# A change to a kernel

A Trainium2 kernel in raw Bass. Each change is traced through the code before it is run; then its result is given, and at the end why.

## The inputs

From the reference program:

~~~python
kernel_name = 'mk_macaron_d2_jaxref_r8_7b9735'
~~~

The reference program's inputs, by name, type and shape:

~~~text
L0_attn_x: float32 [1, 2048, 128]
L0_attn_wq: float32 [128, 128]
L0_attn_bq: float32 [128]
L0_attn_wk: float32 [128, 128]
L0_attn_bk: float32 [128]
L0_attn_wv: float32 [128, 128]
L0_attn_bv: float32 [128]
L0_attn_wo: float32 [128, 128]
L0_attn_bo: float32 [128]
L0_attn_qn_w: float32 [8]
L0_attn_kn_w: float32 [8]
L0_ffn_gate_w: float32 [8, 128]
L0_ffn_gate_b: float32 [8]
L0_ffn_w1: float32 [8, 512, 128]
L0_ffn_b1: float32 [8, 512]
L0_ffn_w2: float32 [8, 128, 512]
L0_ffn_b2: float32 [8, 128]
L1_attn_A_log: float32 [64]
L1_attn_D: float32 [128]
L1_attn_C_re: float32 [128, 64]
L1_attn_C_im: float32 [128, 64]
L1_attn_log_dt: float32 [128]
L1_ffn_norm1_w: float32 [128]
L1_ffn_norm2_w: float32 [128]
L1_ffn_Wq: float32 [128, 128]
L1_ffn_Wdkv: float32 [64, 128]
L1_ffn_Wuk: float32 [128, 64]
L1_ffn_Wuv: float32 [128, 64]
L1_ffn_Wo: float32 [128, 128]
L1_ffn_ln_g: float32 [64]
L1_ffn_ln_b: float32 [64]
L1_ffn_gate_w: float32 [4, 128]
L1_ffn_gate_b: float32 [4]
L1_ffn_W1: float32 [4, 512, 128]
L1_ffn_b1: float32 [4, 512]
L1_ffn_W2: float32 [4, 128, 512]
L1_ffn_b2: float32 [4, 128]
~~~

## The kernel

This version passes the check below. Parts that the changes do not touch are left out, as marked.

~~~python
from contextlib import ExitStack
import concourse.bass as bass
from concourse import mybir
F32 = mybir.dt.float32
BF16 = mybir.dt.bfloat16
U32 = mybir.dt.uint32
ALU = mybir.AluOpType
ACT = mybir.ActivationFunctionType
AX = mybir.AxisListType
P = 128
T = 2048
NT = T // P
# ... lines 13 to 58 left out
def build(nc, ins, out, upto=6):
    with ExitStack() as ctx:
# ... lines 61 to 86 left out
        def take(start, n, dt=F32):
# ... lines 88 to 144 left out
        def keep_warm(bank, n):
            for _ in range(n):
                pe.matmul(psum[:, bank, :].rearrange("p (a k) -> p a k", k=P), identb[:], counts[:].unsqueeze(1).broadcast_to([P, GT, P]),
                          start=True, stop=True)
# ... lines 149 to 272 left out
        def turn_rows_pe(f, src, wait_row, gate=None, n_exp=0, warm=0, ahead=lambda: None, banks=(5, 5)):
# ... lines 274 to 278 left out
            for g in range(NG):
# ... lines 280 to 283 left out
                if g < 2:
                    keep_warm(4, warm >> g)
# ... lines 286 to 387 left out
        def slots_dve(c, k, tiles, done, places, read=None):
# ... lines 389 to 392 left out
            told(dve.tensor_tensor(place, of_i(places), region_start[:, 0:n_exp].unsqueeze(1).broadcast_to([P, n, n_exp]), ALU.add), read)
# ... lines 394 to 463 left out
        def moe_sp(c):
# ... lines 465 to 470 left out
            for s in range(TILES[c]):
# ... lines 472 to 477 left out
                elif q == 0 or s % GT == 0:
# ... lines 479 to 636 left out
        def macaron_ffn(c, f, n, x_ready):
# ... lines 638 to 647 left out
            places = [psum[:, 2 + k, 0:2 * GT * NE0] for k in range(2)]
            def place_half(k):
                place_pe(c, k, halves[k], 2 * GT * k, places[k]).then_inc(place_made, 1)
# ... lines 651 to 658 left out
            else:
                chain(dve.tensor_scalar(region_start[:], order0[:], -float(T), float(NE0 * T), ALU.mult, ALU.add))
                pool.wait_ge(regions_in, 16 * N_FILLS)
                for k in range(2):
# ... lines 663 to 667 left out
                    slots_dve(c, k, halves[k], 2 * GT * k, places[k])
# ... lines 669 to 1031 left out
                        to = psum[PARTS[j], k, 0:4 * NT].rearrange("p (m A r) -> p m r A", A=2, r=2)
                        from_ = by_x(ln_)[PARTS[k], :, :, j].rearrange("p m (r A) -> p m r A", r=2)
                        mm = pe.matmul(to, ident[PARTS[k], PARTS[k]], from_, start=True, stop=True)
                mm.then_inc(f_spread, 1)
            def project_out_pe():
                for g in range(NG):
                    pe.wait_ge(fm_copied, NG * f + g + 1)
                    if g >= 2:
                        pe.wait_ge(f_added, g - 1)
                    for i in group(g):
                        mm = pe.matmul(psum[:, 4 + g % 2, (i % GT) * P:(i % GT + 1) * P], YT[:, i * P:(i + 1) * P], wo0[:],
                                       start=True, stop=True)
                    mm.then_inc(f_projected, 1)
            def project_out_dve():
                dve.wait_ge(f_x, 1)
                for g in range(NG):
                    dve.wait_ge(f_projected, g + 1)
                    dst = X[:, rows_of(g), :]
                    dve.tensor_tensor(dst, psum[:, 4 + g % 2, :].rearrange("p (i d) -> p i d", i=GT), dst, ALU.add).then_inc(f_added, 1)
            fitness_dve()
            fitness_act()
            fitness_pe()
            pool.tensor_tensor(X[:, :, :], X[:, :, :], bo[:].unsqueeze(1).broadcast_to([P, NT, D]), ALU.add).then_inc(f_x, 1)
            turn_rows_pe(f, ACC, lambda i: pe.wait_ge(f_rows, i + 1))
            for g in range(NG):
                act.wait_ge(fm_turned, NG * f + g + 1)
                act.activation(YT[:, cols_of(g)], psum[:, 6 + g % 2, :], ACT.Identity, bias=bias_col).then_inc(fm_copied, 1)
            project_out_pe()
            project_out_dve()
            leave_stage()
        l_scaled, l_rows, l_turned, l_yt, l_lat_made, l_lat = (
            sem(n) for n in ("l_scaled", "l_rows", "l_turned", "l_yt", "l_lat_made", "l_lat"))
        l_var, l_var_root, l_lat_normed, l_lat_turned, l_lat_t, l_kv_made, l_kv_act, l_kv_dve = (
            sem(n) for n in ("l_var", "l_var_root", "l_lat_normed", "l_lat_turned", "l_lat_t", "l_kv_made", "l_kv_act", "l_kv_dve"))
        l_padded, l_rotated, l_part, l_copied, l_keys_turned, l_keys_act, l_keys_dve = (
            sem(n) for n in ("l_padded", "l_rotated", "l_part", "l_copied", "l_keys_turned", "l_keys_act", "l_keys_dve"))
        q_projected, q_raw, q_split = sem("q_projected"), sem("q_raw"), sem("q_split")
        a_put, a_got, a_max_put, a_max_got, a_cut = (sem(n) for n in ("a_put", "a_got", "a_max_put", "a_max_got", "a_cut"))
        a_least, a_chained, a_weighed, a_took, a_cleared = (sem(n) for n in ("a_least", "a_chained", "a_weighed", "a_took", "a_cleared"))
        o_squared, o_mean, o_root, o_rows = (sem(n) for n in ("o_squared", "o_mean", "o_root", "o_rows"))
        skip_in = sem("skip_in")
        zero_out = sem("zero_out")
        back_in, rates_in, pair_made, rates_made, far_made, far_scaled, taps_out, toep_in, neg_made, near_made, near_exp = (
            sem(n) for n in ("back_in", "rates_in", "pair_made", "rates_made", "far_made", "far_scaled", "taps_out", "toep_in",
                             "neg_made", "near_made", "near_exp"))
        HALVES = [[(g, hq) for hq in (k, k + 1)] for k in (0, 2) for g in range(NG)]
        ORDER = [unit for half in HALVES[:NG] + HALVES[:NG - 1:-1] for unit in half]
        UNITS, LEAD, N_PROB = len(ORDER), 9, 6
        LAST = {g: max(v for v in range(UNITS) if ORDER[v][0] == g) for g in range(NG)}
        ROUTED, LATE = range(2 * GT, NT), range(0, 2 * GT)
        L_TILES = slice(2 * GT, NT)
        TILES_OF = [GT * (g + 1) for g, _ in ORDER]
        TILES_TO = [sum(TILES_OF[:v]) for v in range(UNITS + 1)]
        def pairs_of_items(g):
            own = GW * g
            pairs = [((i, a, 2 + c), False, [(i, a, GW * c, GW)]) for i in range(GT) for a in range(2) for c in range(g)]
            pairs += [((slice(2 * p, 2 * p + 2), slice(0, 2), 0), True,
                       [(i, a, own + P * i, P) for i in (2 * p, 2 * p + 1) for a in range(2)]) for p in range(2)]
            pairs += [((3, a, 1), False, [(3, a, own, 3 * P)]) for a in range(2)]
            pairs += [((i, slice(0, 2), 1), False, [(i, a, own, i * P) for a in range(2)]) for i in (2, 1)]
            return pairs
        ITEMS = [pairs_of_items(g) for g, _ in ORDER]
        N_OF = [2 * len(pairs) for pairs in ITEMS]
        ITEMS_TO = [sum(N_OF[:v]) for v in range(UNITS + 1)]
        N_ITEMS = ITEMS_TO[UNITS]
        def plan(far):
            places = []
            start = [ITEMS_TO[v + 1] + LEAD for v in range(UNITS)] + [N_ITEMS + LEAD + 4 * TILES_OF[-1]]
            half_at = [start[v] + (start[v + 1] - start[v]) * s / (2 * TILES_OF[v]) for v in range(UNITS) for s in range(2 * TILES_OF[v])]
            half_at += [half_at[-1] + 2 * k for k in range(1, 24)]
            for v in range(UNITS):
                places += [(ITEMS_TO[v] + m - m % 2, "max", (v, m)) for m in range(N_OF[v])]
                places += [(ITEMS_TO[v] - 8 if v else -1, "plain", v), (start[v] - 3.1, "shift", v)]
                places += [(half_at[2 * (TILES_TO[v] + j) + a] - 0.4, "score", (v, j, a)) for j in range(TILES_OF[v]) for a in range(2)]
                for j in range(TILES_OF[v]):
                    step = 2 * (TILES_TO[v] + j) + (4 if j == 0 else 3)
                    if j:
                        places += [(half_at[step] + 0.6, "weigh", (v, j, 0))]
                    places += [(half_at[step + (0 < j < TILES_OF[v] - 1)] + 0.6, "weigh", (v, j, 1))]
                places += [(ITEMS_TO[v + 1] + 0.4, "chain", v)]
# ... lines 1112 to 1118 stand in the diff
                if v == LAST[2]:
                    places += [(after[16 + k] + 0.2, name, 0) for k, name in enumerate(
                        ("mean", "root", "norm", "", "", "", "", "logits", "", "", "place")) if name]
                    places += [(after[20 + k] + 0.2, "turn", 2 + k) for k in range(2)]
            places += [(0.2, "query", 2), (0.3, "aside", -1), (ITEMS_TO[3] + 24.2, "query", 3)]
            if far:
                places += [(ITEMS_TO[5] + 4.3 + 3 * a, "power", a) for a in range(64)]
                places += [(ITEMS_TO[10] + 6.2 + 8 * b, "states", b) for b in range(4)]
            events = [(kind, x) for _, kind, x in sorted(places, key=lambda p: p[0])]
            by_act = [e for e in events if e[0] in ("score", "plain", "shift", "query", "states", "rows", "turn")]
            by_dve = [e for e in events if e[0] in ("max", "out", "project", "logits", "place")]
            number = {e: k for ring in (by_act, by_dve) for k, e in enumerate(ring)}
            return events, number, len(by_act), len(by_dve)
        def tile_of(v, j):
            g = ORDER[v][0]
            return GT * g + j if j < GT else j - GT
        def cut(v, j):
            return P * j if j < GT else 0
        PLANS = (plan(True), plan(False))
        ACT_BEFORE, DVE_BEFORE = (0, PLANS[0][2]), (0, PLANS[0][3])
        def latent_prepare(B, n, x_ready):
            keys = take(0, 8 * T // 2, BF16).rearrange("p (a t) -> p a t", a=8)
            split_q = [take((32 + 8 * i) * K, GT * NH * SLOT // 2, BF16).rearrange("p (n s) -> p n s", s=SLOT) for i in range(NG)]
            split_k = [take(k * K, GT * NH * SLOT // 2, BF16).rearrange("p (n s) -> p n s", s=SLOT) for k in (92, 82)]
            values = take(100 * K, NT * NH * 9).rearrange("p (i h d) -> p i h d", i=NT, h=NH)
            lat = take(64 * K, NT * KV).rearrange("p (i d) -> p i d", i=NT)
            lat_t = take(68 * K, T)[0:KV, :]
            raw = take(109 * K, GT * D).rearrange("p (n d) -> p n d", d=HD)
            rest = small[:, 0:4, :].rearrange("p a (n d) -> p (a n) d", d=HD)
            turned = small[:, 4:8, :].rearrange("p a (n d) -> p (a n) d", d=HD)
            early = [take((76 + 2 * k) * K, GT * D).rearrange("p (n d) -> p n d", d=HD) for k in range(3)]
            K_PARTS = ((0, 3, 5), (1, 4), (2,))
            part_of = lambda g, k: split_k[g % 2][:, :, k * HD:(k + 1) * HD]
            def prepare_pe():
                def turn_rows(g):
                    if g >= 2:
                        pe.wait_ge(q_raw, 2 * GT * B + g - 1)
                    for k, i in enumerate(group(g)):
                        pe.wait_ge(l_rows, NT * B + i + 1)
                        mm = pe.transpose(psum[:, 6 + g % 2, k * P:(k + 1) * P], ACC[:, i, :], ident[:])
                    mm.then_inc(l_turned, 1)
                def latent(g):
                    pe.wait_ge(l_yt, NG * B + g + 1)
                    if g >= 2:
                        pe.wait_ge(l_lat_t, NG * B + g - 1)
                    for k, i in enumerate(group(g)):
                        mm = pe.matmul(psum[:, 4 + g % 2, k * KV:(k + 1) * KV], YT[:, i * P:(i + 1) * P], wqd[:, D:D + KV],
                                       start=True, stop=True)
                    mm.then_inc(l_lat_made, 1)
                def project_first(i):
                    if i < GT:
                        pe.wait_ge(l_yt, NG * B + i + 1)
                    else:
                        pe.wait_ge(q_raw, 2 * GT * B + i - 1)
                    pe.matmul(psum[:, 6 + i % 2, 0:D], YT[:, i * P:(i + 1) * P], wqd[:, 0:D], start=True, stop=True).then_inc(q_projected, 1)
                def turn_latent(g):
                    pe.wait_ge(l_lat, NG * B + g + 1)
                    for k, i in enumerate(group(g)):
                        pe.wait_ge(l_lat_normed, NT * B + i + 1)
                        mm = pe.transpose(psum[0:KV, 4 + g % 2, k * P:(k + 1) * P], lat[:, i, :], ident[:])
                    mm.then_inc(l_lat_turned, 1)
                def banks_copied(g, i):
                    pe.wait_ge(l_kv_dve if i % 2 else l_kv_act, 8 * B + 2 * g + i // 2 + 1)
                def banks_turned(g, i):
                    pe.wait_ge(l_keys_dve if i % 2 else l_keys_act, 8 * B + 2 * g + i // 2 + 1)
                def keys_of(g):
                    pe.wait_ge(l_lat_t, NG * B + g + 1)
                    for k, i in enumerate(group(g)):
                        if g in (1, 2):
                            banks_copied(g - 1, k)
                        if g == 3:
                            banks_turned(0, k)
                        pe.matmul(psum[:, k, 0:2 * D], lat_t[:, i * P:(i + 1) * P], wukv[:], start=True, stop=True).then_inc(l_kv_made, 1)
                def turn_keys(g):
                    pe.wait_ge(l_part, 12 * B + 3 * g + 3)
                    pe.wait_ge(l_copied, 12 * B + 3 * g + 3)
                    rows = split_k[g % 2].rearrange("p (i h) s -> p i (h s)", i=GT)
                    for i in range(GT):
                        if g <= 1:
                            banks_copied(g + 2, i)
# ... lines 1199 to 1352 left out
                    if 0 <= k - 1 < NG:
                        rows_scaled(k - 1)
                    if k < NG:
                        x_ready(k)
                        row_statistics(k)
                    if 0 <= k - 2 < NG:
                        latent_statistics(k - 2)
            def prepare_pool():
                if B == 0:
                    own_pool(pool.memset(causal[0], 0.0))
                    own_pool(pool.affine_select(out=causal[0], in_=causal[0], compare_op=ALU.is_ge, fill=MASKED, base=0, pattern=[[-1, P]],
                                                channel_multiplier=1))
                    for r in range(2):
                        here, there = slice(SLOT * r, SLOT * r + SLOT), slice(SLOT - SLOT * r, 2 * SLOT - SLOT * r)
                        own_pool(pool.tensor_copy(causal[1][here, :], causal[0][there, :]))
                        own_pool(pool.tensor_copy(pick[1][here, :], identb[there, :]))
                for part in split_k:
                    own_pool(pool.memset(part[:, :, 48:64], 0.0))
                    pool.memset(part[:, :, 48:51], 1.0)
                own_pool(pool.memset(values[:, :, :, 8:9], 1.0))
                pool.memset(split_q[0][:, :, 48:64], 0.0)
                pool.memset(split_q[2][:, :, 48:64], 0.0)
                pool.memset(split_q[3][:, :, 48:64], 0.0)
                pool.memset(split_q[1][:, :, 48:64], 0.0).then_inc(l_padded, 1)
                pool.wait_ge(l_padded, B + 1)
                for i in range(NT):
                    pool.wait_ge(l_scaled, NG * B + i // GT + 1)
                    pool.tensor_scalar(Y[:, i, :], X[:, i, :], meanvar[:, i, 0:1], scales[:, 0, i:i + 1], ALU.subtract,
                                       ALU.mult).then_inc(ln_normed, 1)
                for i in range(2 * GT):
                    pool.wait_ge(q_raw, 2 * GT * B + i + 1)
                    split_query(i // GT, i % GT, *early, split_q[i // GT])
                pool.wait_ge(q_split, NT * B + 2 * GT)
            prepare_pe()
            prepare_act()
            prepare_dve()
            prepare_pool()
        def split_query(g, i, raw, rest, turned, split_q):
            s, r, d = (t[:, i * NH:(i + 1) * NH, :] for t in (raw, rest, turned))
            sq = split_q[:, i * NH:(i + 1) * NH, :]
            table = lambda k, lo, hi: rope[:, k, GT * g + i, lo:hi].unsqueeze(1).broadcast_to([P, NH, hi - lo])
            own_pool(pool.tensor_tensor(d, s, table(0, 0, HD), ALU.mult))
            own_pool(pool.tensor_tensor(r[:, :, 0:HALF], s[:, :, HALF:HD], table(1, 0, HALF), ALU.mult))
            own_pool(pool.tensor_tensor(r[:, :, HALF:HD], s[:, :, 0:HALF], table(1, HALF, HD), ALU.mult))
            own_pool(pool.tensor_tensor(d, d, r, ALU.add))
            own_pool(pool.memset(sq[:, :, 48:51], 0.0))
            part = d
            for lo, copies in ((0, 3), (3, 2), (5, 1)):
                dst = sq[:, :, lo * HD:(lo + copies) * HD].rearrange("p h (k d) -> p h k d", k=copies)
                part_copy = pool.tensor_copy(dst, part.unsqueeze(2).broadcast_to([P, NH, copies, HD]))
                if lo == 5:
                    part_copy.then_inc(q_split, 1)
                    break
                own_pool(part_copy)
                own_pool(pool.tensor_tensor(r, part, sq[:, :, lo * HD:(lo + 1) * HD], ALU.subtract))
                part = r
        def latent_attention(B, far, n, c):
            events, number, n_act, n_dve = PLANS[B]
            act_base, dve_base, units, tiles = ACT_BEFORE[B], DVE_BEFORE[B], UNITS * B, TILES_TO[UNITS] * B
            keys = take(0, 8 * T // 2, BF16).rearrange("p (a t) -> p a t", a=8)
            split_q = [take((32 + 8 * i) * K, GT * NH * SLOT // 2, BF16).rearrange("p (n s) -> p n s", s=SLOT) for i in range(NG)]
            plain_q, shift_q = ([take((k + 2 * i) * K, 2 * K, BF16).rearrange("p (a t) -> p a t", a=2) for i in range(2)] for k in (64, 68))
            prob = [take((72 + 4 * i) * K, 2 * GW).rearrange("p (k t) -> p k t", k=2) for i in range(N_PROB)]
            values = take(100 * K, NT * NH * 9).rearrange("p (i h d) -> p i h d", i=NT, h=NH)
            raw = take(109 * K, GT * D).rearrange("p (n d) -> p n d", d=HD)
            rest = small[:, 0:4, :].rearrange("p a (n d) -> p (a n) d", d=HD)
            turned = small[:, 4:8, :].rearrange("p a (n d) -> p (a n) d", d=HD)
            row_max = take(98 * K, GT * 4 * 5).rearrange("p (i a r c) -> p i a r c", i=GT, a=2, r=2)
            shift, part_, inv_flat = (take(111 * K + 16 * k, GT * 4) for k in range(3))
            inv_sum = inv_flat.rearrange("p (i h) -> p i h", i=GT)
            ot = take(96 * K, GW)
            back, zero = take(111 * K + 112, P + 1), stats[:].rearrange("p i s -> p (i s)")[:, 0:32]
            k_rev = take(109 * K, GW)
            O_BANK = 4
            def pair_of(event):
                return 2 * (number[event] % 2)
            def bank_of(event):
                return 5 + number[event] % 3
            def attention_pe():
                def pair_free(event, after=0):
# ... lines 1433 to 1438 stand in the diff
                def turn_queries(event):
                    name, v = event
                    g, hq = ORDER[v]
                    half = psum[:, pair_of(event), :].bitcast(BF16).rearrange("p (a t) -> p a t", a=2)
                    if name == "plain":
                        pe.wait_ge(q_split, NT * B + GT * g + GT)
                    else:
                        pe.wait_ge(a_chained, units + v + 1)
                    pair_free(event)
                    for a in range(2):
                        for i in range(GT):
                            pair = split_q[g][:, i * NH + 4 * hq + 2 * a:i * NH + 4 * hq + 2 * a + 2, :]
                            mm = pe.transpose(half[:, a, i * P:(i + 1) * P], pair.rearrange("p h s -> p (h s)"), identb[:])
                    mm.then_inc(a_put, 1)
                def maxima(v, m):
                    g, hq = ORDER[v]
                    _, masked, pieces = ITEMS[v][m // 2]
# ... lines 1456 to 1461 stand in the diff
                            rows = slice(SLOT * r, SLOT * r + SLOT)
                            mm = pe.matmul(psum[:, bank_of(("max", (v, m + r))), at:at + w], plain_q[v % 2][rows, a, i * P:(i + 1) * P],
                                           keys[rows, 2 * hq + a, key:key + w], start=(at == 0), stop=not masked, skip_group_check=True)
                            if at + w == sum(w for _, _, _, w in pieces) and not masked:
                                mm.then_inc(a_max_put, 1)
                        at += w
                    if masked:
                        for half in range(2):
                            for r in range(2):
                                rows, lo = slice(SLOT * r, SLOT * r + SLOT), SLOT * half
                                own = psum[:, bank_of(("max", (v, m + r))), :].rearrange("p (x k) -> p x k", k=P)[:, :, lo:P]
                                of_half = causal[(r + half) % 2][rows, lo:P].unsqueeze(1).broadcast_to([SLOT, 4, P - lo])
                                mm = pe.matmul(own, pick[(r + half) % 2][rows, :], of_half, start=False, stop=True, skip_group_check=True)
                                if half:
                                    mm.then_inc(a_max_put, 1)
                def score(event):
                    v, j, a = event[1]
                    g, hq = ORDER[v]
                    off, b, t = cut(v, j), pair_of(event), tile_of(v, j)
                    pair_free(event, number["shift", v] + 1)
                    for r in range(2):
                        rows = slice(SLOT * r, SLOT * r + SLOT)
                        mm = pe.matmul(psum[:, b + r, off:GW], keys[rows, 2 * hq + a, t * P:(t + 1) * P],
                                       shift_q[v % 2][rows, a, off:GW], start=True, stop=True)
                    mm.then_inc(a_put, 1)
                def weigh(v, j, half):
                    g, hq = ORDER[v]
                    lo, hi, t = max(cut(v, j), GW // 2 * half if j else 0), GW // 2 * (half + 1), 2 * (TILES_TO[v] + j)
                    if j == 0 or half == 0:
                        pe.wait_ge(a_got, act_base + number["score", (v, j, 1)] + 1)
                        if j < GT:
                            pe.wait_ge(a_cut, 2 * GT * (units + v) + 2 * j + 2)
                        if j == 0:
                            pe.wait_ge(a_took, units + v)
                    if lo < hi:
                        for hh in range(4):
                            mm = pe.matmul(psum[32 * hh:32 * hh + 9, O_BANK, lo:hi], values[:, tile_of(v, j), 4 * hq + hh, :],
                                           prob[(t + hh // 2) % N_PROB][:, hh % 2, lo:hi], start=(j == 0), stop=(j == TILES_OF[v] - 1),
                                           skip_group_check=True)
# ... lines 1501 to 1508 stand in the diff
                pe.wait_ge(l_keys_act, 8 * B + 8)
                pe.wait_ge(l_keys_dve, 8 * B + 8)
                pe.wait_ge(q_raw, 2 * GT * (B + 1))
                pe.wait_ge(a_cleared, B + 1)
                pe.wait_ge(l_padded, B + 1)
                for event in events:
                    kind, x = event
                    if kind in ("plain", "shift"):
                        turn_queries(event)
                    elif kind == "max":
                        if x[1] % 2 == 0:
                            maxima(*x)
                    elif kind == "score":
                        score(event)
                    elif kind == "weigh":
                        weigh(*x)
                    elif kind == "out":
                        turn_out(event)
                    elif kind == "query":
                        pair_free(event)
                        for i in range(GT):
                            mm = pe.matmul(psum[:, pair_of(event), i * P:(i + 1) * P], YT[:, (GT * x + i) * P:(GT * x + i + 1) * P],
                                           wqd[:, 0:D], start=True, stop=True)
                        mm.then_inc(a_put, 1)
                    elif kind == "rows":
                        pe.wait_ge(a_max_got, dve_base + number["out", LAST[x]] + 1)
                        pair_free(event)
                        for i in range(GT):
                            mm = pe.transpose(psum[:, pair_of(event), i * P:(i + 1) * P], ACC[:, GT * x + i, :], ident[:])
                        mm.then_inc(a_put, 1)
                    elif kind == "turn":
                        pe.wait_ge(o_rows, NT * B + GT * (x - 1))
                        pair_free(event)
                        for i in range(GT):
                            mm = pe.transpose(psum[:, pair_of(event), i * P:(i + 1) * P], ACC[:, GT * x + i, :], ident[:])
                        mm.then_inc(a_put, 1)
                    elif kind == "logits":
                        for g in (2, 3):
                            pe.wait_ge(a_got, act_base + number["turn", g] + 1)
                        bank_free(event)
                        for k, i in enumerate(ROUTED):
                            mm = pe.matmul(psum[:, bank_of(event), k * NE1:(k + 1) * NE1], YT[:, i * P:(i + 1) * P], gate1[:],
                                           start=True, stop=True)
                        mm.then_inc(a_max_put, 1)
                    elif kind == "place":
                        bank_free(event)
                        place_pe(c, 0, ROUTED, 0, psum[:, bank_of(event), 0:len(ROUTED) * NE1]).then_inc(a_max_put, 1)
                    elif kind == "project":
                        pe.wait_ge(a_got, act_base + number["rows", x] + 1)
                        bank_free(event)
                        for i in range(GT):
                            mm = pe.matmul(psum[:, bank_of(event), i * P:(i + 1) * P], YT[:, (GT * x + i) * P:(GT * x + i + 1) * P], wo1[:],
                                           start=True, stop=True)
                        mm.then_inc(a_max_put, 1)
                    elif kind == "states":
                        pe.wait_ge(far_scaled, x + 1)
                        pair_free(event)
                        for a in range(16 * x, 16 * x + 16):
                            q, k = a % 4, a // 4 % 4
                            mm = pe.matmul(psum[32 * q:32 * q + 32, pair_of(event), k * P:(k + 1) * P], pairs2[:], E_far[:, a, 1:P + 1],
                                           start=True, stop=True)
                        mm.then_inc(a_put, 1)
            def attention_act():
                table_ahead(ACT.Exp)
                act.wait_ge(q_split, NT * B + 2 * GT)
                if far:
                    act.wait_ge(back_in, 16)
                    act.activation(logdt_pair[:], logdt_pair[:], ACT.Exp).then_inc(pair_made, 1)
                    act.activation(alog_col[:], alog_col[:], ACT.Exp).then_inc(pair_made, 1)
                    act.wait_ge(rates_in, 32)
                    act.activation(logdt_all, logdt_all, ACT.Exp).then_inc(pair_made, 1)
                    act.activation(alog_all, alog_all, ACT.Exp).then_inc(pair_made, 1)
                for event in events:
                    kind, x = event
                    if kind in ("score", "plain", "shift", "query", "rows", "states", "turn"):
                        act.wait_ge(a_put, act_base + number[event] + 1)
                        bank = psum[:, pair_of(event), :]
                    if kind == "score":
                        v, j, a = x
                        off, t = cut(v, j), 2 * (TILES_TO[v] + j) + a
# ... lines 1589 to 1592 left out
                    elif kind in ("plain", "shift"):
# ... lines 1594 to 1597 left out
                    elif kind == "query":
                        act.wait_ge(q_split, NT * B + GT * x)
                        act.activation(raw, bank.rearrange("p (n d) -> p n d", d=HD), ACT.Copy).then_inc(a_got, 1)
                    elif kind == "rows":
                        act.activation(YT[:, cols_of(x)], bank, ACT.Copy).then_inc(a_got, 1)
                    elif kind == "turn":
                        act.activation(YT[:, cols_of(x)], bank, ACT.Identity, scale=norm_w[:, 1:2]).then_inc(a_got, 1)
                    elif kind == "root":
                        act.wait_ge(o_mean, 2 * B + 1)
                        act.activation(rstd[:, L_TILES], rstd[:, L_TILES], ACT.Sqrt).then_inc(o_root, 1)
                    elif kind == "states":
# ... lines 1609 to 1612 left out
                    elif kind == "take":
# ... lines 1614 to 1617 left out
                    elif kind == "square":
# ... lines 1619 to 1623 left out
                    elif kind == "power":
# ... lines 1625 to 1627 left out
            def attention_dve():
# ... lines 1629 to 1635 left out
                for event in events:
                    kind, x = event
                    if kind in ("max", "out", "project", "logits", "place"):
                        dve.wait_ge(a_max_put, dve_base + number[event] + 1)
                        bank = psum[:, bank_of(event), :]
# ... lines 1641 to 1657 left out
                    elif kind == "out":
# ... lines 1659 to 1664 left out
                    elif kind == "project":
                        dst = Y[:, rows_of(x), :]
                        dve.tensor_tensor(dst, bank.rearrange("p (i d) -> p i d", i=GT), dst, ALU.add).then_inc(a_max_got, 1)
                    elif kind == "mean":
                        dve.wait_ge(o_squared, NT * B + len(ROUTED))
                        dve.tensor_scalar(rstd[:, L_TILES], rstd[:, L_TILES], 1.0 / D, EPS_RMS, ALU.mult, ALU.add).then_inc(o_mean, 1)
                    elif kind == "norm":
# ... lines 1672 to 1674 left out
                    elif kind == "logits":
                        pick_dve(c, 0, ROUTED, 0, bank[:, 0:len(ROUTED) * NE1], gateb1, order1, (a_max_got, dve_base + number[event] + 1))
                    elif kind == "place":
                        slots_dve(c, 0, ROUTED, 0, bank[:, 0:len(ROUTED) * NE1], (a_max_got, dve_base + number[event] + 1))
            def attention_pool():
# ... lines 1680 to 1712 left out
                for event in events:
# ... lines 1714 to 1716 left out
                    elif kind == "cut":
                        cut_products(*x)
                    elif kind == "aside":
# ... lines 1720 to 1773 left out
        def latent_block(B, n, c, f, x_ready, far):
# ... lines 1775 to 1788 left out
            keep_warm(5, 8)
# ... lines 1790 to 1845 left out
        def state_space(n, x_ready):
# ... lines 1847 to 1861 left out
            def ssm_pe():
# ... lines 1863 to 1871 left out
                keep_warm(5, 10)
# ... lines 1873 to 1998 left out
~~~

## The check

Each version is built for the chip and then run in the instruction-level simulator with its race detector on. The run must end, and the outputs must be finite and agree with the reference within bounds. A version can fail by a data race, a semaphore race, a deadlock, NaN or inf, wrong values, a read of memory that it has not written, or a refusal by the build. The simulator fills memory that was never written with NaN and refuses most reads of bytes that still belong to an earlier tile.

## Change 1, to the kernel above

~~~diff
--- before.py
+++ after.py
@@ -1112,7 +1112,7 @@
                 places += [(half_at[2 * (TILES_TO[v] + j) + a] + 1.4, "cut", (v, j, a)) for j in range(GT) for a in range(2)]
                 places += [(half_at[2 * (TILES_TO[v] + GT) - 1] + 1.5, "aside", v)]
                 after = half_at[2 * TILES_TO[v + 1]:]
-                places += [(after[2] - 0.2, "take", v), (after[4] - 0.2, "out", v)]
+                places += [(after[2] - 0.2, "take", v), (int(after[4] - 0.2) // 2 * 2 - 0.01, "out", v)]
                 if v in LAST.values():
                     steps = (6, 10, 14) if ORDER[v][0] >= 2 else (6, 8, 9)
                     places += [(after[k] - 0.2, name, ORDER[v][0]) for k, name in zip(steps, ("rows", "project", "square"))]
@@ -1433,6 +1433,15 @@
                     least = max(number[event] - 1, after)
                     if B or least > 0:
                         pe.wait_ge(a_got, act_base + least)
+                def thin_pairs():
+                    thin, found = True, set()
+                    for kind, x in events:
+                        if kind == "weigh":
+                            thin = x[1] == TILES_OF[x[0]] - 1 and x[2] == 1
+                        elif kind == "max" and thin:
+                            found.add(x)
+                    return found
+                thin = thin_pairs()
                 def bank_free(event):
                     if B or number[event] >= 3:
                         pe.wait_ge(a_max_got, dve_base + number[event] - 2)
@@ -1456,6 +1465,8 @@
                     if m == 0:
                         pe.wait_ge(a_got, act_base + number["plain", v] + 1)
                     bank_free(("max", (v, m + 1)))
+                    if (v, m) in thin:
+                        keep_warm(bank_of(("max", (v, m))), 1)
                     at = 0
                     for i, a, key, w in pieces:
                         for r in range(2):
@@ -1501,8 +1512,9 @@
                         if half:
                             mm.then_inc(a_weighed, 1)
                 def turn_out(event):
+                    bank_free(event)
+                    keep_warm(bank_of(event), 2)
                     pe.wait_ge(a_took, units + event[1] + 1)
-                    bank_free(event)
                     for i in range(GT):
                         mm = pe.transpose(psum[:, bank_of(event), i * P:(i + 1) * P], ot[:, i * P:(i + 1) * P], ident[:])
                     mm.then_inc(a_max_put, 1)
~~~

### Trace

1. The hunks, in order.
- Hunk 1 (`plan`): the "out" event of unit v moves from `after[4] - 0.2` to `int(after[4] - 0.2) // 2 * 2 - 0.01`. This alters the sorted `events` and the `number` values of the DVE ring, hence banks 5 to 7 through `bank_of`.
- Hunk 2: `thin_pairs` builds a set of (v, m) in Python and emits no instruction.
- Hunk 3 (`maxima`): for a pair in `thin`, one `keep_warm` matmul writes `bank_of(("max", (v, m)))`, a whole 2 KiB bank.
- Hunk 4 (`turn_out`): `bank_free(event)` now precedes the `a_took` wait, with two `keep_warm` matmuls between them into the event's bank.

2. Does hunk 3 overwrite a bank still being read? `bank_free(("max", (v, m + 1)))` waits `a_max_got` for `number - 2`. With k the number of (v, m), that wait is for k-1 completions, so events up to k-2 have been read. The last user of bank k % 3 is k-3, and m+1's is k-2. Both are done. The pair needs consecutive numbers: both max events share one even position, and "out" now sits at an even integer minus 0.01, outside the pair. This closes on that `bank_free` line.

3. Does the warm data leak into the maxima? The real matmul with `start=(at == 0)` covers all 128 partitions. By the Trainium skill's PSUM page, a first matmul clears the written bits over the whole 2 KiB bank and the quadrants written, so later pieces with `start=False` overwrite untouched columns. The warm values are lost, as intended. In `turn_out`, the transposes fill all four 128-column blocks of the bank after the warm matmuls. TensorE matmuls complete in program order, so the later writes win.

4. Operands of `keep_warm`: `identb` and `counts` are used by the existing function at `keep_warm(5, 8)` in `latent_block`. The output is [P, 4, 128] fp32, 512 columns, one bank, which is legal. Whether `counts` is rewritten by the router during attention lies in left-out lines of `pick_dve`; the position of those events is compared in step 9.

5. Hunk 1 needs real numbers. `pairs_of_items(g)` gives 8g + 2 + 2 + 2 pairs, so N_OF = 16g + 12: 12, 28, 44, 60 for g = 0 to 3. TILES_OF is 4, 8, 12, 16. `HALVES[:NG] + HALVES[:NG - 1:-1]` gives g = 0,0,1,1,2,2,3,3,3,3,2,2,1,1,0,0, with UNITS 16. ITEMS_TO is 0, 12, 24, 52, 80, 124, 168, 228, 288, 348, 408, 452, 496, 524, 552, 564, 576. `start[v] = ITEMS_TO[v + 1] + 9`. The half step in unit u is N_OF[u+1] / (2 * TILES_OF[u]).

6. Can "out" of v fall before the last "weigh" of v? The last tile j = T-1 has `step = 2 * (TILES_TO[v] + j) + 3`. That is 2*TILES_TO[v+1] + 1, and `(0 < j < TILES_OF[v] - 1)` is False, so both of its halves are placed at `after[1] + 0.6`.
- v = 0: unit 1 starts at 33 with step 28/8 = 3.5. The last weigh is at 36.5 + 0.6 = 37.1. The old out is 47 - 0.2 = 46.8; the new one is 45.99. It follows the weigh.
- v = 6: unit 7 starts at 297, step 1.875. The weigh is at 299.475. The old out is 304.3; the new one is 303.99. Fine.
- v = 10: unit 11 starts at 505, step 28/24 = 1.167. The weigh is at 506.77. The old out is 509.47; the new one is 507.99. Fine.
- v = 15: the tail starts at 601 with step 2 after half_at[-1] = 599. The weigh is at 603.6; the out at 608.8 becomes 607.99. Fine.

7. The gap is 3 steps minus 0.8, and the rounding takes off at most just over 2, so only a small step is dangerous. The smallest step is unit 13: N_OF[14] / 16 = 12/16 = 0.75, which concerns v = 12. `start[13]` = 552 + 9 = 561. `after[1]` = 561.75, so `("weigh", (12, 7, 0))` and `("weigh", (12, 7, 1))` are at 562.35. `after[4]` = 564.0; the old out was 563.8. The new one is int(563.8) = 563, // 2 * 2 = 562, minus 0.01 = 561.99. "out" of unit 12 now sorts before both halves of its own last weigh, by 0.36. It also sorts before its "take" at 562.3.

8. What does PE do there? `turn_out(("out", 12))` issues its `bank_free`, the two warm matmuls, then `pe.wait_ge(a_took, units + 13)`. PE is one in-order queue, and the last weigh of v = 12 stands behind that wait. Its half 1 carries `mm.then_inc(a_weighed, 1)` and has `stop=(j == TILES_OF[v] - 1)`. The ACT "take" of unit 12 must supply the thirteenth `a_took`. Its exact wait is left out (lines 1614 to 1617), but it takes the finished sum from `O_BANK`, and `a_weighed` is what PE raises per tile for it. Thus take 12 waits for weigh (12, 7, 1), and PE waits for take 12 before issuing it. Could an earlier take meet the count? Takes 0 to 11 give only 12 increments; `units + 13` needs the thirteenth. The cycle has no exit, and DVE then waits on `a_max_put` for the out transposes.

9. Could something else fail sooner? The router's "logits" and "place" follow `after[16 + k]` of v = 11, whose index 16 is unit 13's start at 561. Logits lands at 566.45, past the stall at 561.99, so a `counts` conflict there would come later. The reordered waits of hunk 4 raise no such question for units 0 to 11: their weighs precede the out, and the warm bank is already free.

10. Weighing: the warm matmuls are covered by `bank_free` and overwritten afterwards. The rounded "out" position breaks one unit, v = 12, on every schedule, since event order is fixed in Python. It already bites in the first latent block (B = 0). The forecast is that PE and ACT block on each other. The remaining doubt is only the unseen wait of "take".

Verdict before the run: it deadlocks (chance of passing: 4 in 100).

### Result

The version deadlocked.

~~~text
DeadlockException: Deadlock detected!
simulate(): machine quiescent with 48 timeline(s) still parked — deadlock:
  core 0 I-13343: parked on SemWait { wait: SyncWait { sync_type: semaphore, id: 227, ant_name: Some("a_took"), wait_mode: sem_ge_imm, wait_value: Some(13), wait_reg: None }, receive_overhead_ns: 29 }
  core 0 I-14804: parked on SemWait { wait: SyncWait { sync_type: semaphore, id: 219, ant_name: Some("a_put"), wait_mode: sem_ge_imm, wait_value: Some(329), wait_reg: None }, receive_overhead_ns: 4 }
  core 0 I-16181: parked on SemWait { wait: SyncWait { sync_type: semaphore, id: 221, ant_name: Some("a_max_put"), wait_mode: sem_
~~~

## Trying a fix

Step 7 found it. `a_took` 13 is `units + 12 + 1` at B = 0. `a_put` 329 awaits ring number 328, score (13, 1, 0) at 562.1, behind "out" 12 on PE and before take 12 on ACT. The `a_max_put` value is cut off.

~~~diff
--- before.py
+++ after.py
@@ -1113,5 +1113,6 @@
                 places += [(half_at[2 * (TILES_TO[v] + GT) - 1] + 1.5, "aside", v)]
                 after = half_at[2 * TILES_TO[v + 1]:]
-                places += [(after[2] - 0.2, "take", v), (int(after[4] - 0.2) // 2 * 2 - 0.01, "out", v)]
+                out_at = max(int(after[4] - 0.2) // 2, int(after[2]) // 2 + 1) * 2 - 0.01
+                places += [(after[2] - 0.2, "take", v), (out_at, "out", v)]
                 if v in LAST.values():
                     steps = (6, 10, 14) if ORDER[v][0] >= 2 else (6, 8, 9)
~~~

"out" 12 moves to 563.99, after score (13, 1, 0), its take at 562.3 and its last weighs at 562.35, still just before a max pair. The other fifteen units keep their rounded places, all behind take and weigh. Both rings are renumbered consistently, and no accumulation or buffer changes. What remains is a conflict in left-out lines, such as a write to `counts` beside the new warm matmuls, that the deadlock hid. Chance of passing: 86 in 100.

The patched version passed the check.

The pass confirms that the rounded place of unit 12's "out" was the fault; the patched version was not run on a chip. The patch cures the cycle and gives up only that unit's rounding down. "Both rings are renumbered consistently" is false: "out" stands only in `by_dve`, where it swaps with the max pair at 562, and ACT's ring keeps its numbers. "No accumulation or buffer changes" says too much as well: the swap changes the PSUM banks that `bank_of` gives these three events. The warm matmuls of `maxima` and `turn_out` passed together; neither hunk was tested alone.

## Why change 1 failed

The deciding rule is in the code: a queue may not wait for work that needs its own later instructions. Before the change, "out" stood three half steps minus 0.8 behind its unit's last weighs, which stayed positive at the smallest step. A chip would hang too (not run): the Trainium skill's PSUM page makes ScalarE's queue strict FIFO, and PE's program stops at the wait.

The trace in hindsight. The forecast was right. Step 7 decided it; recounting gives the same numbers, and its step is the only one in the plan below the roughly 0.94 needed. Step 3's "lost" says too much: an item with key `(1, slice(0, 2), 1)` writes only 256 of its bank's 512 columns, and one with key `(3, a, 1)` only 384. Where such an item is warmed, the warm values stay in the rest, which the patched version shows to be harmless in this check. Step 8 rested in part on left-out lines, the wait inside "take". The result shows the doubt was not needed: ACT is parked at a score that sorts before the take, so it never reaches it. Step 2 is consistent with the patched version, which keeps the warm matmuls. Step 4's doubt about `counts` is settled for the simulator's check only.

To carry over. When a change rounds or moves a place in a sorted event plan that in-order engines share, recompute it for every unit, the one with the smallest step first, and check that the work its wait depends on, on every queue, still sorts before it.
